# A change to a kernel

A Trainium2 kernel in raw Bass. Each change is traced through the code before it is run; then its result is given, and at the end why.

## The inputs

From the reference program:

~~~python
kernel_name = 'mk_prb_d1_jaxref_r2_d10c29'
_drawn_inputs = setup_inputs
def setup_inputs(seed: int=0):
    np.random.seed(seed)
    _w = jnp.asarray
    def _L0_attn_setup():
        import jax, jax.numpy as jnp
        import numpy as np
        B, S, D, H = (4, 1024, 512, 16)
        HD = D // H
        key = jax.random.key(seed)
        ks = jax.random.split(key, 5)
        s = 1.0 / np.sqrt(D)
        return {'x': jax.random.normal(ks[0], (B, S, D), dtype=jnp.float32), 'W_attn': jax.random.normal(ks[1], (D, 3 * D), dtype=jnp.float32) * s, 'b_attn': jnp.zeros((3 * D,), dtype=jnp.float32), 'W_proj': jax.random.normal(ks[2], (D, D), dtype=jnp.float32) * s, 'b_proj': jnp.zeros((D,), dtype=jnp.float32)}
    _L0_attn_in = _L0_attn_setup()
    def _L0_ffn_setup():
        import jax, jax.numpy as jnp
        import numpy as np
        BLOCK = 16
        _GRID = jnp.array([0.0, 0.5, 1.0, 1.5, 2.0, 3.0, 4.0, 6.0], dtype=jnp.float32)
        _MID = jnp.array([0.25, 0.75, 1.25, 1.75, 2.5, 3.5, 5.0], dtype=jnp.float32)
        def fp4_quant_dequant(x):
            shape = x.shape
            xb = x.reshape(shape[:-1] + (shape[-1] // BLOCK, BLOCK))
            scale = jnp.max(jnp.abs(xb), axis=-1, keepdims=True) / 6.0
            scale = jnp.maximum(scale, jnp.float32(1e-12))
            xn = xb / scale
            idx = jnp.searchsorted(_MID, jnp.abs(xn))
            q = _GRID[idx] * jnp.sign(xn) * scale
            return q.reshape(shape)
        def fp4_linear(x, w):
            xq = fp4_quant_dequant(x)
            wq = fp4_quant_dequant(w)
            return jnp.einsum('bsk,nk->bsn', xq, wq)
        key = jax.random.key(seed)
        k1, k2, k3, k4 = jax.random.split(key, 4)
        H, I = (512, 1408)
        x = jax.random.normal(k1, (4, 2048, H), dtype=jnp.float32)
        w_gate = jax.random.normal(k2, (I, H), dtype=jnp.float32) * 0.02
        w_up = jax.random.normal(k3, (I, H), dtype=jnp.float32) * 0.02
        w_down = jax.random.normal(k4, (H, I), dtype=jnp.float32) * 0.02
        return {'x': x, 'w_gate': w_gate, 'w_up': w_up, 'w_down': w_down}
    _L0_ffn_in = _L0_ffn_setup()
    _d = {'L0_attn_x': _L0_attn_in['x'], 'L0_attn_W_attn': _L0_attn_in['W_attn'], 'L0_attn_b_attn': _L0_attn_in['b_attn'], 'L0_attn_W_proj': _L0_attn_in['W_proj'], 'L0_attn_b_proj': _L0_attn_in['b_proj'], 'L0_ffn_w_gate': _L0_ffn_in['w_gate'], 'L0_ffn_w_up': _L0_ffn_in['w_up'], 'L0_ffn_w_down': _L0_ffn_in['w_down']}
    _x0 = _d['L0_attn_x']
    _d['L0_attn_x'] = jax.random.normal(jax.random.fold_in(jax.random.key(seed), 1), (8, 1024, 512), dtype=_x0.dtype)
    del _x0
    return _d
def setup_inputs(seed=0):
    import zlib
    import numpy as np
    out = dict(_drawn_inputs(seed))
    spreads = {'L0_attn_b_attn': (0.0, 0.1), 'L0_attn_b_proj': (0.0, 0.1)}
    factors = {}
    for name, (base, spread) in spreads.items():
        noise = np.random.default_rng([zlib.crc32(name.encode()), seed]).standard_normal(out[name].shape)
        drawn = base * np.exp(spread * noise) if base else spread * noise
        out[name] = jnp.asarray(drawn.astype(out[name].dtype))
    for name, factor in factors.items():
        out[name] = (out[name] * factor).astype(out[name].dtype)
    return out
~~~

## The kernel

This version passes the check below. Parts that the changes do not touch are left out, as marked.

~~~python
from contextlib import ExitStack
import concourse.bass as bass
from concourse import mybir
P = 128
ALU = mybir.AluOpType
ACT = mybir.ActivationFunctionType
AX = mybir.AxisListType
F32 = mybir.dt.float32
F32R = mybir.dt.float32r
BF16 = mybir.dt.bfloat16
HEADS = 16
EPS = 1e-5
# ... lines 13 to 17 left out
def attention(nc, x, w_attn, b_attn, w_proj, b_proj, qk_scratch, ones_scratch, inv_scratch, acc, norm_stats):
    B, S, D = x.shape
    HD = D // HEADS
    KC = D // P
    ST = S // P
    HG = P // HD
    G = HEADS // HG
    PAIRS = HEADS // 2
    HP = 2 * HD
    QC = 512
    NQ = S // QC
    PER = QC // P
    NQK = 2 * G * NQ
    SCALE = float(HD) ** -0.5
    KS = 3 * HD
    KM = KS + 2
    UNITS = [(c, kt, max(0, kt * P - c * QC)) for c in reversed(range(NQ)) for kt in range((c + 1) * PER)]
    NU = len(UNITS)
    ENDS = [i + 1 for i, (c, kt, _) in enumerate(UNITS) if kt == (c + 1) * PER - 1]
    ST_RING, PT_RING, SLOTS, XR = 3, 3, 4, 4
    TILES = 2 * ST
    TILE = [(h, q) for h in range(2) for t in range(ST // 2) for q in (ST - 1 - t, t)]
    SHARE = [2 if off == 0 else 1 if off < QC - P else 0 for _, _, off in UNITS]
    M_UNIT = ENDS[0] - 1
    EARLY = sum(SHARE[M_UNIT + 1:])
    INV_UNIT = 4
    assert sum(SHARE) == TILES and SHARE[M_UNIT] == 0
# ... lines 45 to 54 stand in the diff
            return ctx.enter_context(nc.sbuf_tensor(name, shape, dt))
        def sem(name):
            return ctx.enter_context(nc.semaphore(name))
        wa = sb("wa", [P, 2, KC, 3 * D], F32R)
        wp = sb("wp", [P, KC, D])
        bqk = sb("bqk", [P, 2 * G])
        bv = sb("bv", [P, D])
        bp = sb("bp", [P, D])
        xs = sb("xs", [P, XR, D])
        st6 = sb("st6", [P, 2, 6])
        mv = sb("mv", [P, ST, 2])
        arena = sb("arena", [P, 2, KC, S], F32R)
# ... lines 67 to 72 left out
        yt = sb("yt", [P, G, S])
        ysum = sb("ysum", [P, NQ, QC])
        den = sb("den", [P, 2 * S // P])
        inv = sb("inv", [P, 2 * S // P])
        res = sb("res", [P, 2, D])
        ob = sb("ob", [P, 2, D])
# ... lines 79 to 83 left out
        eps = sb("eps", [P, 1])
        carrier = sb("carrier", [P, 1])
        mhalf = sb("mhalf", [P, 1])
        ps_dense = ctx.enter_context(nc.psum_tensor("ps_dense", [P, 2, 512], F32))
        ps_s = ctx.enter_context(nc.psum_tensor("ps_s", [P, S], F32))
        ps_st = ctx.enter_context(nc.psum_tensor("ps_st", [P, ST_RING, 512], F32))
        ps_y = ctx.enter_context(nc.psum_tensor("ps_y", [P, QC], F32))
# ... lines 91 to 96 left out
        x_in = [sem(f"a_x_in{i}") for i in range(XR)]
        bn_part = sem("a_bn_part")
        bn_tile = sem("a_bn_tile")
        var_eps = sem("a_var_eps")
        rstd = sem("a_rstd")
        normed = sem("a_normed")
        kept = sem("a_kept")
        d_full = sem("a_d_full")
        t_hi, t_lo = sem("a_t_hi"), sem("a_t_lo")
        qk_hi, qk_lo = sem("a_qk_hi"), sem("a_qk_lo")
        qk_out = [sem(f"a_qk_out{i}") for i in range(2)]
        v_done = sem("a_v_done")
        stack_in = [sem(f"a_stack_in{i}") for i in range(SLOTS)]
# ... lines 110 to 116 left out
        pv_done = sem("a_pv_done")
        y_copy = sem("a_y_copy")
        den_in = sem("a_den_in")
# ... lines 120 to 125 stand in the diff
        o_sum = sem("a_o_sum")
        o_out = [sem(f"a_o_out{i}") for i in range(2)]
# ... lines 128 to 134 stand in the diff
        def w_stage(k):
            return flat_pt[:, (k % 2) * 3 * D:(k % 2 + 1) * 3 * D]
        def stack(p):
            s = p % SLOTS
            return stack01[:, s] if s < 2 else arena[:, s - 2]
        def bank(kind, i):
            return ps_dense[:, DN[kind, i] % 2]
        def y_rows(p):
            o = p * 2 % HG * HD
            return o, HP - o
# ... lines 145 to 157 stand in the diff
            for k in range(KC):
                if k >= 2:
                    sp.wait_ge(w_lo, k - 1)
                sp.dma_start(w_stage(k), w_attn[k * P:(k + 1) * P, :]).then_inc(w_load[k % 2], DMA)
            sp.dma_start(wp[:, :, :], w_proj.rearrange("(k p) n -> p k n", p=P)).then_inc(b_load, DMA)
            sp.dma_start(bqk[:, :], b_attn[0:2 * D].rearrange("(g p) -> p g", p=P),
                         allow_slow_non_contiguous=True).then_inc(b_load, DMA)
            sp.dma_start(bv[:, :], b_attn[2 * D:3 * D].unsqueeze(0).to_broadcast([P, D])).then_inc(b_load, DMA)
            sp.dma_start(bp[:, :], b_proj.unsqueeze(0).to_broadcast([P, D])).then_inc(b_load, DMA)
            for s in LOOPED:
                sp.sem_inc(s, ONE)
# ... lines 169 to 187 stand in the diff
                        sp.dma_start(stack(p)[KS + j:KS + j + 1, 0:2].rearrange("o h (t n) -> o h t n", t=ST).bitcast(F32),
                                     mr[:, j].bitcast(F32)).then_inc(m_in, DMA)
# ... lines 190 to 212 stand in the diff
                    for h in range(2):
                        for n in range(NQ):
                            first = (h * S + UNITS[ENDS[n] - 1][0] * QC) // den.shape[1]
# ... lines 216 to 224 stand in the diff
                for p in range(PAIRS):
                    if p:
                        invert(p - 1)
                    if p + 1 < PAIRS:
# ... lines 229 to 236 stand in the diff
            pool.memset(identb[:, :], 0.0)
            pool.memset(causal[:, :], 0.0)
            pool.memset(mx[:, :, :], 0.0)
            pool.memset(causal_t[:, :], 0.0).then_inc(zeroed, 1)
            pool.memset(eps[:, :], EPS)
            pool.memset(mhalf[:, :], -0.5)
# ... lines 243 to 247 left out
            pool.affine_select(out=causal[:, :], in_=causal[:, :], compare_op=ALU.is_ge, fill=MASKED,
                               base=0, pattern=[[-1, P]], channel_multiplier=1)
            pool.affine_select(out=causal_t[:, :], in_=causal_t[:, :], compare_op=ALU.is_ge, fill=MASKED,
# ... lines 251 to 262 stand in the diff
                for t in range(2):
# ... lines 264 to 277 stand in the diff
                dve.wait_ge(w_hi, k + 1)
# ... lines 279 to 297 stand in the diff
                    nc.vector.tensor_tensor(arena[:, 1, :, cols], bank("T", t).rearrange("p (k n) -> p k n", k=KC),
                                            arena[:, 0, :, cols].bitcast(F32), ALU.subtract).then_inc(t_lo, 1)
                def row_max(p, n):
                    h, q = TILE[n]
                    dve.wait_ge(s_full, ONE + b * PAIRS * TILES + p * TILES + n + 1)
                    nc.vector.tensor_reduce(mx[:, p % 2, h * ST + q:h * ST + q + 1], scores_bank(p, n)[:, 0:(q + 1) * P], axis=AX.X,
                                            op=ALU.max, negate=True).then_inc(s_max, 1)
                def split_max(p):
                    dve.wait_ge(m_full, ONE + b * PAIRS + p + 1)
                    dve.wait_ge(m_in, ONE + b * PAIRS * 2 * DMA + p * 2 * DMA)
                    nc.vector.tensor_copy(mr[:, 0], ps_s[0:TILES, 0:P]).then_inc(m_hi, 1)
                    dve.wait_ge(m_hi, ONE + b * PAIRS + p + 1)
                    nc.vector.tensor_tensor(mr[:, 1], ps_s[0:TILES, 0:P], mr[:, 0].bitcast(F32),
                                            ALU.subtract).then_inc(m_lo, 1)
                def leave(p, n):
# ... lines 313 to 352 stand in the diff
                    for u in range(NU):
                        tiles = beside(p, u)
                        for n in tiles[:1]:
                            row_max(*n)
                        if u in ENDS:
                            leave(p, ENDS.index(u))
                        if u == 0 and p:
                            leave(p - 1, NQ - 1)
                        for n in tiles[1:]:
                            row_max(*n)
                        if u == M_UNIT and p + 1 < PAIRS:
# ... lines 364 to 373 stand in the diff
                act.wait_ge(w_load[k % 2], (k // 2 + 1) * DMA)
                nc.scalar.activation(wa[:, 0, k], w_stage(k), ACT.Copy).then_inc(w_hi, 1)
# ... lines 376 to 396 stand in the diff
                    for h in range(2):
                        act.wait_ge(st_full, ONE + b * PAIRS * NU * 2 + 2 * w + h + 1)
# ... lines 399 to 409 stand in the diff
        def _(pe):
            pe.wait_ge(w_lo, KC)
            pe.wait_ge(b_load, 4 * DMA)
            pe.wait_ge(consts, 2)
            with pe.Fori(0, B) as b:
                def emptied(kind, i):
                    n = DN[kind, i] - 2
                    if n < 0:
                        pe.wait_ge(o_sum, ONE + b * ST)
                        return
                    k, j = DENSE[n]
# ... lines 421 to 431 stand in the diff
                    out = scores_bank(p, n)
                    if n == 0:
# ... lines 434 to 441 stand in the diff
                    for k0 in range(0, keys, 512):
                        k1 = min(k0 + 512, keys)
                        last = nc.tensor.matmul(out[:, k0:k1], qs, stack(p)[0:KS, 2 + h, k0:k1], start=True,
# ... lines 445 to 453 stand in the diff
                def transposed_scores(p, u):
                    c, kt, off = UNITS[u]
                    for h in range(2):
                        w = (p * NU + u) * 2 + h
                        pe.wait_ge(st_exp, ONE + b * PAIRS * NU * 2 + max(w - ST_RING + 1, 0))
                        out = ps_st[:, w % ST_RING, 0:QC - off]
                        diagonal = kt >= c * PER
                        last = nc.tensor.matmul(out, stack(p)[0:KM, 2 + h, kt * P:(kt + 1) * P],
                                                stack(p)[0:KM, h, c * QC + off:(c + 1) * QC], start=True,
                                                stop=not diagonal)
                        if diagonal:
                            last = nc.tensor.matmul(out[:, 0:P], identb[:, :], causal_t[:, :], start=False, stop=True)
# ... lines 466 to 504 stand in the diff
                    p, u = divmod(w, NU)
                    tiles = beside(p, u)
                    if u == 0:
                        pe.wait_ge(m_in, ONE + b * PAIRS * 2 * DMA + (p + 1) * 2 * DMA)
                    transposed_scores(p, u)
                    for n in tiles[:1]:
                        scores(*n)
                    if w:
                        times_v(*divmod(w - 1, NU))
                    for n in tiles[1:]:
                        scores(*n)
# ... lines 516 to 526 stand in the diff
    N, D = x.shape
    F = w_gate.shape[0]
    KC, FC = D // P, F // P
# ... lines 530 to 535 left out
    DMA = 16
    ONE = 1
    with ExitStack() as ctx:
        def sb(name, shape, dt=F32):
            return ctx.enter_context(nc.sbuf_tensor(name, shape, dt))
        def sem(name):
            return ctx.enter_context(nc.semaphore(name))
# ... lines 543 to 560 left out
        ps = ctx.enter_context(nc.psum_tensor("f_ps", [P, 3, 2, 512], F32))
        ps_o = ctx.enter_context(nc.psum_tensor("f_ps_o", [P, D], F32))
# ... lines 563 to 569 left out
        x_in, a_in, o_out = sem("f_x_in"), sem("f_a_in"), sem("f_o_out")
# ... lines 571 to 586 left out
        def quantise(chain, base, src, t, d, a, sc, scaled, absed, abs_value, done):
            step = [0]
            def link(ins):
                step[0] += 1
                ins.then_inc(chain, 1)
                nc.vector.wait_ge(chain, base + step[0])
# ... lines 593 to 596 left out
            nc.vector.tensor_tensor(blocks(t), blocks(src), wide(sc[:, 2]), ALU.mult).then_inc(scaled, 1)
            nc.vector.wait_ge(absed, abs_value)
            link(nc.vector.scalar_tensor_tensor(out=d, in0=a, scalar=1.5 * ROUND, in1=t, op0=ALU.max, op1=ALU.add))
            nc.vector.scalar_tensor_tensor(out=d, in0=a, scalar=1.5 * ROUND, in1=d, op0=ALU.max,
                                           op1=ALU.subtract).then_inc(done[0], 1)
            nc.vector.wait_ge(done[0], done[1])
            nc.vector.tensor_tensor(blocks(t), blocks(d), wide(sc[:, 1]), ALU.mult).then_inc(done[2], 1)
        x_d, h_d, w_d = sem("f_x_d"), sem("f_h_d"), sem("f_w_d")
        block = ctx.enter_context(nc.Block())
        def parts(cols):
# ... lines 607 to 609 left out
        def _(sp):
            sp.sem_inc(w_t, ONE)
            sp.sem_inc(w_lo, ONE)
            with sp.Fori(0, FC) as j:
                for gu, w in enumerate((w_gate, w_up)):
                    sp.wait_ge(w_t, ONE + j * 2 + gu)
                    sp.dma_start(h[:, 0:D], w[bass.ds(j * P, P), :]).then_inc(w_in, DMA)
            with sp.Fori(0, DR) as j:
                sp.wait_ge(w_t, ONE + j + 2 * FC)
                sp.dma_start(h[:, :], w_down[bass.ds(j * P, P), :]).then_inc(w_in, DMA)
            def load_x(t):
                sp.dma_start(xt[:, :], x[bass.ds(t * P, P), :]).then_inc(x_in, DMA)
            def load_acc(t):
                sp.dma_start(at[:, :], acc[bass.ds(t * P, P), :]).then_inc(a_in, DMA)
            def store(t):
                sp.wait_ge(o_add, t + 1)
                sp.dma_start(out[bass.ds(t * P, P), :], ot[:, :]).then_inc(o_out, DMA)
# ... lines 627 to 640 left out
            sp.wait_ge(o_out, NT * DMA)
        @block.gpsimd
        def _(pool):
# ... lines 644 to 658 left out
        def _(dve):
            def one(w, j, first, some, tile):
                cols = D if w < 2 else F
# ... lines 662 to 664 left out
                for n, (f, k) in enumerate(some):
                    dst = out_of(w, j, f, k)
                    dve.wait_ge(w_hi, first + n + 1)
                    nc.vector.tensor_tensor(dst(1), ps[:, n, 0, 0:k * P].rearrange("p (k n) -> p k n", k=k),
                                            dst(0).bitcast(F32), ALU.subtract).then_inc(w_lo, 1)
            weight_tiles(dve, one)
            def quantise_x(t):
                dve.wait_ge(x_in, t * DMA + DMA)
                if not isinstance(t, int) or t:
                    dve.wait_ge(xt_lo, t)
                nc.vector.tensor_scalar(xd[:, :], xt[:, :], norm_stats[:, bass.ds(t, 1), 0], norm_stats[:, bass.ds(t, 1), 1],
                                        ALU.subtract, ALU.mult).then_inc(x_n, 1)
# ... lines 677 to 683 left out
            def times_up(t, c):
                f, n = CH[c]
                dve.wait_ge(s_done, t * 3 + c + 1)
                nc.vector.tensor_tensor(h[:, f:f + n], silu[:, c, 0:n], ps[:, [0, 1, 1][c], 1, 0:n],
                                        ALU.mult).then_inc(h_mul, 1)
# ... lines 689 to 694 left out
            def low_of_x(t):
                dve.wait_ge(xt_hi, t + 1)
                nc.vector.tensor_tensor(xqt[:, 1], ps[:, 2, 0].rearrange("p (k n) -> p k n", k=KC),
                                        xqt[:, 0].bitcast(F32), ALU.subtract).then_inc(xt_lo, 1)
            def add(t):
                dve.wait_ge(a_in, t * DMA + DMA)
                dve.wait_ge(o_full, t + 1)
                if not isinstance(t, int) or t:
                    dve.wait_ge(o_out, t * DMA)
                nc.vector.tensor_tensor(ot[:, :], ps_o[:, :], at[:, :], ALU.add).then_inc(o_add, 1)
            def step(t, first=False, second=False, last=False):
                if not first:
                    quantise_h(t - 1)
                times_up(t, 0)
                times_up(t, 1)
                if not first and not second:
                    add(t - 2)
                if not first:
                    low_of_h(t - 1, 0)
                    low_of_h(t - 1, 1)
                if not last:
                    quantise_x(t + 1)
                times_up(t, 2)
                if not last:
                    low_of_x(t + 1)
# ... lines 720 to 757 left out
            def high_of_x(t):
                act.wait_ge(xt_full, t + 1)
                nc.scalar.activation(xqt[:, 0], ps[:, 2, 0].rearrange("p (k n) -> p k n", k=KC), ACT.Copy).then_inc(xt_hi, 1)
            def step(t, first=False, last=False):
                if not first:
                    abs_h(t - 1)
                silu_of(t, 0)
                silu_of(t, 1)
                if not first:
                    high_of_h(t - 1, 0)
                    high_of_h(t - 1, 1)
                if not last:
                    abs_x(t + 1)
                silu_of(t, 2)
                if not last:
                    high_of_x(t + 1)
# ... lines 774 to 794 left out
            def transpose_x(t):
                pe.wait_ge(x_q, t + 1)
                for k in range(KC):
                    last = nc.tensor.transpose(ps[:, 2, 0, k * P:(k + 1) * P], xq[:, k * P:(k + 1) * P], ident[:, :])
                last.then_inc(xt_full, 1)
# ... lines 800 to 820 left out
            def step(t, first=False, second=False, last=False):
                pe.wait_ge(xt_lo, t + 1)
                if not first:
                    pe.wait_ge(ht_lo, t * 2 - 2)
                gate_up(t, 0)
                if not first:
                    pe.wait_ge(h_mul, t * 3)
                gate_up(t, 1)
                if not first:
                    pe.wait_ge(h_q, t)
                    transpose_h(t - 1, 0)
                    pe.wait_ge(h_mul, t * 3 + 1)
                    transpose_h(t - 1, 1)
                pe.wait_ge(h_mul, t * 3 + 2)
                gate_up(t, 2)
                if first:
                    transpose_x(t + 1)
                else:
                    pe.wait_ge(ht_lo, t * 2)
                    if not second:
                        pe.wait_ge(o_add, t - 1)
                    down(t - 1, next_x=not last)
# ... lines 843 to 856 left out
    B, S, D = x.shape
    groups = D // P
    with ExitStack() as ctx:
        qk_scratch = nc.dram_tensor("qk_scratch", (2, 2, groups, P, S), F32).ap()
        ones_scratch = nc.dram_tensor("ones_scratch", (2, S), F32).ap()
        inv_scratch = nc.dram_tensor("inv_scratch", (2, S), F32).ap()
        acc = nc.dram_tensor("acc_scratch", (B, S, D), F32).ap()
        norm_stats = ctx.enter_context(nc.sbuf_tensor("norm_stats", [P, B * S // P, 2], F32))
# ... lines 865 to 875 left out
    arrays, args = {}, []
# ... lines 877 to 885 left out
~~~

## The check

Each version is built for the chip and then run in the instruction-level simulator with its race detector on. The run must end, and the outputs must be finite and agree with the reference within bounds. A version can fail by a data race, a semaphore race, a deadlock, NaN or inf, wrong values, a read of memory that it has not written, or a refusal by the build. The simulator fills memory that was never written with NaN and refuses most reads of bytes that still belong to an earlier tile.

## Change 1, to the kernel above

~~~diff
--- before.py
+++ after.py
@@ -45,10 +45,18 @@
     def beside(p, u):
         first = TILES + EARLY + p * TILES + sum(SHARE[:u])
         return [divmod(n, TILES) for n in range(first, first + SHARE[u]) if n < PAIRS * TILES]
-    DENSE = [("T", t) for t in range(ST)] + [("QK", i) for i in range(NQK)] + [("V", t) for t in range(ST)]
-    DENSE += [("P", t) for t in range(ST)]
+    AHEAD = 2 * NQ
+    QK = [(g, r, c) for c in range(NQ) for g in range(AHEAD // 2) for r in range(2)]
+    QK += [(g, r, c) for g in range(AHEAD // 2, G) for r in range(2) for c in range(NQ)]
+    GROUP0 = max(i for i, (g, _, _) in enumerate(QK) if g == 0) + 1
+    OUT = [*range(ST // 2, ST), *range(ST // 2)]
+    PROJ = """QK0 QK1 QK2 T4 QK3 T5 V0 T6 V1 T7 V2 QK4 QK5 V3 QK6 QK7 QK8 QK9
+              V4 QK10 QK11 V5 QK12 QK13 QK14 QK15 V6 V7""".split()
+    PROJ = [(use.rstrip("0123456789"), int(use.lstrip("TQKV"))) for use in PROJ]
+    DENSE = [("T", t) for t in range(XR)] + PROJ + [("P", k) for k in range(ST)]
     DN = {use: i for i, use in enumerate(DENSE)}
     ND = len(DENSE)
+    assert NQ == 2 and XR == PER and AHEAD == ST - XR and len(QK) == NQK and len(PROJ) == NQK + ST + ST - XR
     assert ND % 2 == 0 and (PAIRS * NU * 2) % ST_RING == 0 and (PAIRS * NU) % PT_RING == 0
     with ExitStack() as ctx:
         def sb(name, shape, dt=F32):
@@ -120,6 +128,7 @@
         inverted = sem("a_inverted")
         inv_out = sem("a_inv_out")
         inv_in = sem("a_inv_in")
+        last_inverted = sem("a_last_inverted")
         y_div = sem("a_y_div")
         res_in = [sem(f"a_res_in{i}") for i in range(2)]
         o_res = sem("a_o_res")
@@ -128,7 +137,7 @@
         ONE = 1
         LOOPED = [*x_in, bn_part, bn_tile, var_eps, rstd, normed, kept, d_full, t_hi, t_lo, qk_hi, qk_lo, *qk_out,
                   v_done, *stack_in, s_full, s_max, m_full, m_hi, m_lo, m_in, st_full, st_exp, pv_done, y_copy, den_in, inverted,
-                  inv_out, inv_in, y_div, *res_in, o_res, o_sum, *o_out]
+                  last_inverted, inv_out, inv_in, y_div, *res_in, o_res, o_sum, *o_out]
         DMA = 16
         LOADS = 7
         flat_pt = pt[:, :, :, :].rearrange("p r h n -> p (r h n)")
@@ -145,13 +154,18 @@
         def over_heads():
             return stage[:, 0].rearrange("p a n -> p (a n)")
         def scores_bank(p, n):
-            return ps_s[:, :] if p == 0 or n % 2 == 0 else ps_dense[:, :, :].rearrange("p a n -> p (a n)")
+            return ps_s[:, :] if p == 0 or n % 2 == 0 else ps_dense[:, 0]
+        def y_bank(n):
+            return ps_dense[:, 1] if n == 0 else ps_y[:, :]
         def filled(eng, b, kind, i):
             eng.wait_ge(d_full, ONE + b * ND + DN[kind, i] + 1)
-        def score_steps():
-            return {use: n for n, use in enumerate(DENSE[ST + NQK - ST:ST + NQK + ST])}
-        FIRST = score_steps()
-        assert len(FIRST) == TILES
+        AMID = {use: n for n, use in enumerate(PROJ[-2 - TILES // 2:-2])}
+        NEEDS = {("QK", i): (c + 1) * PER for i, (_, _, c) in enumerate(QK)}
+        NEEDS.update({("V", t): t + 1 for t in range(ST)})
+        def batches(eng, body):
+            with eng.Fori(0, B - 1) as b:
+                body(b, False)
+            body(B - 1, True)
         block = ctx.enter_context(nc.Block())
         @block.sync
         def _(sp):
@@ -169,19 +183,23 @@
             sp.wait_ge(consts, 1)
             sp.dma_start(ones_scratch.rearrange("o (t n) -> (o t) n", n=HD), ones[0:2 * S // HD, :]).then_inc(ones_out, DMA)
             sp.wait_ge(ones_out, DMA)
-            with sp.Fori(0, B) as b:
-                for t in range(ST):
-                    sp.wait_ge(t_hi, ONE + b * ST + max(t - XR + 1, 0))
-                    sp.dma_start(xs[:, t % XR], x[b, t * P:(t + 1) * P, :]).then_inc(x_in[t % XR], DMA)
-                def load(p):
+            def load_x(b, t):
+                sp.wait_ge(t_hi, ONE + b * ST + max(t - XR + 1, 0))
+                sp.dma_start(xs[:, t % XR], x[b, t * P:(t + 1) * P, :]).then_inc(x_in[t % XR], DMA)
+            for t in range(XR):
+                load_x(0, t)
+            def body(b, last):
+                for t in range(XR, ST):
+                    load_x(b, t)
+                def stack_loads(p):
                     g, o = p * 2 // HG, p * 2 % HG * HD
-                    for r, parts in ((0, (0, 1, 0)), (1, (0, 0, 1))):
-                        for j, part in enumerate(parts):
-                            sp.dma_start(stack(p)[j * HD:(j + 1) * HD, 2 * r:2 * r + 2].bitcast(F32),
-                                         qk_scratch[r, part, g, o:o + HP].rearrange("(h d) n -> d h n", h=2))\
-                              .then_inc(stack_in[p % SLOTS], DMA)
-                    sp.dma_start(stack(p)[KS:KM, 2:4].bitcast(F32),
-                                 ones_scratch.unsqueeze(1).to_broadcast([2, 2, S])).then_inc(stack_in[p % SLOTS], DMA)
+                    loads = [(stack(p)[j * HD:(j + 1) * HD, 2 * r:2 * r + 2],
+                              qk_scratch[r, part, g, o:o + HP].rearrange("(h d) n -> d h n", h=2))
+                             for r, parts in ((0, (0, 1, 0)), (1, (0, 0, 1))) for j, part in enumerate(parts)]
+                    loads.append((stack(p)[KS:KM, 2:4], ones_scratch.unsqueeze(1).to_broadcast([2, 2, S])))
+                    return [(p, *load) for load in loads]
+                def load(p, dst, src):
+                    sp.dma_start(dst.bitcast(F32), src).then_inc(stack_in[p % SLOTS], DMA)
                 def maxima(p):
                     sp.wait_ge(m_lo, ONE + b * PAIRS + p + 1)
                     for j in range(2):
@@ -190,23 +208,27 @@
                 loaded = sp.snap(ONE + b * (PAIRS // SLOTS) * LOADS * DMA)
                 for s in range(SLOTS):
                     sp.wait_ge(stack_in[s], loaded)
-                for i in range(NQK):
-                    g, r, c = i // (2 * NQ), i // NQ % 2, i % NQ
+                waiting = stack_loads(0) + stack_loads(1)
+                for i, (g, r, c) in enumerate(QK):
                     sp.wait_ge(qk_lo, ONE + b * NQK + i + 1)
                     sp.dma_start(qk_scratch[r, :, g, :, c * QC:(c + 1) * QC].rearrange("l p n -> p l n"),
                                  stage[:, i % 2].bitcast(F32)).then_inc(qk_out[i % 2], DMA)
-                    if i == 2 * NQ - 1:
-                        sent = sp.snap(ONE + b * (NQK // 2) * DMA + NQ * DMA)
+                    if i == GROUP0:
+                        sent = sp.snap(ONE + b * (NQK // 2) * DMA + GROUP0 // 2 * DMA)
                         for h in range(2):
                             sp.wait_ge(qk_out[h], sent)
-                        load(0)
-                        load(1)
+                    if i >= GROUP0:
+                        for _ in range(3):
+                            if waiting:
+                                load(*waiting.pop(0))
+                assert not waiting
                 maxima(0)
                 sent = sp.snap(ONE + b * (NQK // 2) * DMA + (NQK // 2) * DMA)
                 for h in range(2):
                     sp.wait_ge(qk_out[h], sent)
                 for p in range(2, SLOTS):
-                    load(p)
+                    for args in stack_loads(p):
+                        load(*args)
                 def invert(p):
                     o, d = y_rows(p)
                     sp.wait_ge(y_copy, ONE + b * PAIRS * NQ + (p + 1) * NQ)
@@ -216,9 +238,9 @@
                             sp.dma_start(den[first:first + QC // den.shape[1], :],
                                          ysum[d + h * HD:d + h * HD + 1, n].rearrange("o (a k) -> o a k", k=den.shape[1]))\
                               .then_inc(den_in, DMA)
-                    sp.wait_ge(inverted, ONE + b * PAIRS + p + 1)
+                    sp.wait_ge(inverted, ONE + b * (PAIRS - 1) + p + 1)
                     sp.dma_start(inv_scratch.rearrange("h (a k) -> (h a) k", k=den.shape[1]), inv[:, :]).then_inc(inv_out, DMA)
-                    sp.wait_ge(inv_out, ONE + b * PAIRS * DMA + (p + 1) * DMA)
+                    sp.wait_ge(inv_out, ONE + b * (PAIRS - 1) * DMA + (p + 1) * DMA)
                     for h in range(2):
                         sp.dma_start(over_heads()[o + h * HD:o + (h + 1) * HD].bitcast(F32),
                                      inv_scratch[h:h + 1, :].to_broadcast([HD, S])).then_inc(inv_in, DMA)
@@ -229,8 +251,12 @@
                         maxima(p + 1)
                     if p + SLOTS < PAIRS:
                         sp.wait_ge(st_exp, ONE + b * PAIRS * NU * 2 + (p + 1) * NU * 2)
-                        load(p + SLOTS)
-                invert(PAIRS - 1)
+                        for args in stack_loads(p + SLOTS):
+                            load(*args)
+                    if p + 2 == PAIRS and not last:
+                        for t in range(XR):
+                            load_x(b + 1, t)
+            batches(sp, body)
         @block.gpsimd
         def _(pool):
             pool.memset(ident[:, :], 0.0)
@@ -251,12 +277,16 @@
                                base=0, pattern=[[1, P]], channel_multiplier=-1).then_inc(consts, 1)
             pool.wait_ge(consts, 2)
             pool.wait_ge(b_load, 4 * DMA)
-            with pool.Fori(0, B) as b:
-                for t in range(ST):
-                    pool.wait_ge(bn_tile, ONE + b * ST + t + 1)
-                    nc.gpsimd.tensor_tensor(mv[:, t, 1:2], mv[:, t, 1:2], eps[:, :], ALU.add).then_inc(var_eps, 1)
-                    pool.wait_ge(var_eps, ONE + b * ST + t + 1)
-                    nc.gpsimd.tensor_tensor(mv[:, t, 1:2], mv[:, t, 1:2], mhalf[:, :], ALU.pow).then_inc(rstd, 1)
+            def inv_std(b, t):
+                pool.wait_ge(bn_tile, ONE + b * ST + t + 1)
+                nc.gpsimd.tensor_tensor(mv[:, t, 1:2], mv[:, t, 1:2], eps[:, :], ALU.add).then_inc(var_eps, 1)
+                pool.wait_ge(var_eps, ONE + b * ST + t + 1)
+                nc.gpsimd.tensor_tensor(mv[:, t, 1:2], mv[:, t, 1:2], mhalf[:, :], ALU.pow).then_inc(rstd, 1)
+            for t in range(XR):
+                inv_std(0, t)
+            def body(b, last):
+                for t in range(XR, ST):
+                    inv_std(b, t)
                 def x_and_bias(t):
                     pool.wait_ge(res_in[t % 2], ONE + b * (ST // 2) * DMA + (t // 2 + 1) * DMA)
                     nc.gpsimd.tensor_tensor(res[:, t % 2], res[:, t % 2], bp[:, :], ALU.add).then_inc(o_res, 1)
@@ -264,14 +294,24 @@
                     x_and_bias(t)
                 for p in range(PAIRS):
                     g, (o, _) = p * 2 // HG, y_rows(p)
-                    pool.wait_ge(inv_in, ONE + b * PAIRS * 2 * DMA + (p + 1) * 2 * DMA)
+                    direct = p == PAIRS - 1
+                    if not direct:
+                        pool.wait_ge(inv_in, ONE + b * (PAIRS - 1) * 2 * DMA + (p + 1) * 2 * DMA)
                     for n in range(NQ):
                         c = UNITS[ENDS[n] - 1][0]
                         cols = slice(c * QC, (c + 1) * QC)
-                        nc.gpsimd.tensor_tensor(yt[o:o + HP, g, cols], ysum[o:o + HP, n],
-                                                over_heads()[o:o + HP, cols].bitcast(F32), ALU.mult).then_inc(y_div, 1)
+                        if direct:
+                            pool.wait_ge(last_inverted, ONE + b * NQ + n + 1)
+                        by = ob[o:o + HP, n] if direct else over_heads()[o:o + HP, cols].bitcast(F32)
+                        nc.gpsimd.tensor_tensor(yt[o:o + HP, g, cols], ysum[o:o + HP, n], by, ALU.mult).then_inc(y_div, 1)
+                    if p == PAIRS - 2 and not last:
+                        pool.wait_ge(y_div, ONE + b * PAIRS * NQ + (p + 1) * NQ)
+                        for t in range(XR):
+                            inv_std(b + 1, t)
+                pool.wait_ge(y_div, ONE + b * PAIRS * NQ + PAIRS * NQ)
                 for t in range(2, ST):
                     x_and_bias(t)
+            batches(pool, body)
         @block.vector
         def _(dve):
             for k in range(KC):
@@ -279,19 +319,23 @@
                 nc.vector.tensor_tensor(wa[:, 1, k], w_stage(k), wa[:, 0, k].bitcast(F32), ALU.subtract).then_inc(w_lo, 1)
             dve.wait_ge(b_load, 4 * DMA)
             dve.wait_ge(consts, 2)
-            with dve.Fori(0, B) as b:
-                def stats(t):
-                    dve.wait_ge(x_in[t % XR], ONE + b * (ST // XR) * DMA + (t // XR + 1) * DMA)
-                    nc.vector.bn_stats(st6[:, t % 2], xs[:, t % XR]).then_inc(bn_part, 1)
-                    if t == 0:
-                        dve.wait_ge(kept, ONE + b)
-                    dve.wait_ge(bn_part, ONE + b * ST + t + 1)
-                    nc.vector.memset(carrier[:, :], 0.0)
-                    nc.vector.bn_aggr(mv[:, t], st6[:, t % 2]).then_inc(bn_tile, 1)
-                def norm(t):
-                    dve.wait_ge(rstd, ONE + b * ST + t + 1)
-                    nc.vector.tensor_scalar(xs[:, t % XR], xs[:, t % XR], mv[:, t, 0:1], mv[:, t, 1:2],
-                                            ALU.subtract, ALU.mult).then_inc(normed, 1)
+            def stats(b, t):
+                dve.wait_ge(x_in[t % XR], ONE + b * (ST // XR) * DMA + (t // XR + 1) * DMA)
+                nc.vector.bn_stats(st6[:, t % 2], xs[:, t % XR]).then_inc(bn_part, 1)
+                if t == 0:
+                    dve.wait_ge(kept, ONE + b)
+                dve.wait_ge(bn_part, ONE + b * ST + t + 1)
+                nc.vector.memset(carrier[:, :], 0.0)
+                nc.vector.bn_aggr(mv[:, t], st6[:, t % 2]).then_inc(bn_tile, 1)
+            def norm(b, t):
+                dve.wait_ge(rstd, ONE + b * ST + t + 1)
+                nc.vector.tensor_scalar(xs[:, t % XR], xs[:, t % XR], mv[:, t, 0:1], mv[:, t, 1:2],
+                                        ALU.subtract, ALU.mult).then_inc(normed, 1)
+            for t in range(XR):
+                stats(0, t)
+            for t in range(XR):
+                norm(0, t)
+            def body(b, last):
                 def low_of_x(t):
                     dve.wait_ge(t_hi, ONE + b * ST + t + 1)
                     cols = slice(t * P, (t + 1) * P)
@@ -313,40 +357,52 @@
                     if n == 0:
                         dve.wait_ge(y_div, ONE + b * PAIRS * NQ + p * NQ)
                     dve.wait_ge(pv_done, ONE + b * PAIRS * NU + p * NU + ENDS[n])
-                    nc.vector.tensor_copy(ysum[:, n], ps_y[:, :]).then_inc(y_copy, 1)
+                    nc.vector.tensor_copy(ysum[:, n], y_bank(n)).then_inc(y_copy, 1)
+                def invert_last(n):
+                    o, d = y_rows(PAIRS - 1)
+                    dve.wait_ge(o_out[n], ONE + b * (ST // 2) * DMA)
+                    dve.wait_ge(y_copy, ONE + b * PAIRS * NQ + (PAIRS - 1) * NQ + n + 1)
+                    nc.vector.reciprocal(ob[o:o + HP, n], ysum[d:d + HP, n]).then_inc(last_inverted, 1)
                 def invert(p):
-                    dve.wait_ge(den_in, ONE + b * PAIRS * 2 * NQ * DMA + (p + 1) * 2 * NQ * DMA)
+                    dve.wait_ge(den_in, ONE + b * (PAIRS - 1) * 2 * NQ * DMA + (p + 1) * 2 * NQ * DMA)
                     nc.vector.reciprocal(inv[:, :], den[:, :]).then_inc(inverted, 1)
-                def add(t):
-                    dve.wait_ge(o_out[t % 2], ONE + b * (ST // 2) * DMA + (t // 2) * DMA)
-                    dve.wait_ge(o_res, ONE + b * ST + t + 1)
-                    filled(dve, b, "P", t)
-                    nc.vector.tensor_tensor(ob[:, t % 2], bank("P", t), res[:, t % 2], ALU.add).then_inc(o_sum, 1)
-                stats(0)
-                for t in range(ST):
-                    if t + 1 < ST:
-                        if t + 1 >= XR:
-                            low_of_x(t + 1 - XR)
-                        stats(t + 1)
-                    norm(t)
-                for t in range(ST - XR, ST):
-                    low_of_x(t)
-                dve.wait_ge(rstd, ONE + b * ST + ST)
-                nc.vector.tensor_copy(norm_stats[:, bass.ds(b * ST, ST), :], mv[:, :, :]).then_inc(kept, 1)
-                for i in range(NQK):
-                    g, r = i // (2 * NQ), i // NQ % 2
+                def add(k):
+                    if k >= 2:
+                        dve.wait_ge(o_out[k % 2], ONE + b * (ST // 2) * DMA + (k // 2) * DMA)
+                    if k == 1:
+                        dve.wait_ge(y_div, ONE + b * PAIRS * NQ + PAIRS * NQ)
+                    dve.wait_ge(o_res, ONE + b * ST + k + 1)
+                    filled(dve, b, "P", k)
+                    nc.vector.tensor_tensor(ob[:, k % 2], bank("P", k), res[:, k % 2], ALU.add).then_inc(o_sum, 1)
+                def low_of_qk(i):
+                    g, r, c = QK[i]
                     dve.wait_ge(qk_hi, ONE + b * NQK + i + 1)
                     nc.vector.scalar_tensor_tensor(out=stage[:, i % 2, 1], in0=bank("QK", i),
                                                    scalar=bqk[:, r * G + g:r * G + g + 1],
                                                    in1=stage[:, i % 2, 0].bitcast(F32), op0=ALU.add,
                                                    op1=ALU.subtract).then_inc(qk_lo, 1)
-                    if ("QK", i) in FIRST:
-                        row_max(0, FIRST["QK", i])
-                for t in range(ST):
+                def v_of(t):
                     filled(dve, b, "V", t)
                     nc.vector.tensor_tensor(v[:, t], bank("V", t), bv[:, :], ALU.add).then_inc(v_done, 1)
-                    row_max(0, FIRST["V", t])
-                split_max(0)
+                def keep():
+                    dve.wait_ge(rstd, ONE + b * ST + ST)
+                    nc.vector.tensor_copy(norm_stats[:, bass.ds(b * ST, ST), :], mv[:, :, :]).then_inc(kept, 1)
+                aside = {("QK", 0): [(stats, b, 4)], ("QK", 1): [(norm, b, 4), (stats, b, 5)],
+                         ("QK", 2): [(norm, b, 5), (stats, b, 6)], ("QK", 3): [(norm, b, 6), (stats, b, 7)],
+                         ("V", 0): [(norm, b, 7), (keep,)]}
+                for t in range(XR):
+                    low_of_x(t)
+                for use in PROJ:
+                    kind, i = use
+                    if use in AMID:
+                        row_max(0, 2 * AMID[use])
+                    {"T": low_of_x, "QK": low_of_qk, "V": v_of}[kind](i)
+                    if use in AMID:
+                        row_max(0, 2 * AMID[use] + 1)
+                    for step, *args in aside.get(use, []):
+                        step(*args)
+                    if use == PROJ[-3]:
+                        split_max(0)
                 for n in range(EARLY):
                     row_max(1, n)
                 for p in range(PAIRS):
@@ -364,10 +420,18 @@
                             split_max(p + 1)
                         if u == INV_UNIT and p:
                             invert(p - 1)
+                        if p == PAIRS - 1 and not last:
+                            if u < XR:
+                                stats(b + 1, u)
+                            if u == M_UNIT:
+                                for t in range(XR):
+                                    norm(b + 1, t)
+                invert_last(0)
                 leave(PAIRS - 1, NQ - 1)
-                invert(PAIRS - 1)
-                for t in range(ST):
-                    add(t)
+                invert_last(1)
+                for k in range(ST):
+                    add(k)
+            batches(dve, body)
         @block.scalar
         def _(act):
             for k in range(KC):
@@ -376,21 +440,28 @@
             act.wait_ge(w_lo, KC)
             act.wait_ge(b_load, 4 * DMA)
             with act.Fori(0, B) as b:
-                for t in range(ST):
+                def high_of_x(t):
                     filled(act, b, "T", t)
                     nc.scalar.activation(arena[:, 0, :, t * P:(t + 1) * P],
                                          bank("T", t).rearrange("p (k n) -> p k n", k=KC), ACT.Copy).then_inc(t_hi, 1)
-                for i in range(NQK):
-                    g, r = i // (2 * NQ), i // NQ % 2
+                for t in range(XR):
+                    high_of_x(t)
+                for kind, i in PROJ:
+                    if kind == "T":
+                        high_of_x(i)
+                    if kind != "QK":
+                        continue
+                    g, r, _ = QK[i]
                     act.wait_ge(qk_out[i % 2], ONE + b * (NQK // 2) * DMA + (i // 2) * DMA)
                     filled(act, b, "QK", i)
                     nc.scalar.activation(stage[:, i % 2, 0], bank("QK", i), ACT.Identity,
                                          bias=bqk[:, r * G + g:r * G + g + 1]).then_inc(qk_hi, 1)
-                def load(t):
-                    act.wait_ge(o_sum, ONE + b * ST + max(t - 1, 0))
-                    act.dma_start(res[:, t % 2], x[b, t * P:(t + 1) * P, :]).then_inc(res_in[t % 2], DMA)
-                for t in range(2):
-                    load(t)
+                def load(k):
+                    t = OUT[k]
+                    act.wait_ge(o_sum, ONE + b * ST + max(k - 1, 0))
+                    act.dma_start(res[:, k % 2], x[b, t * P:(t + 1) * P, :]).then_inc(res_in[k % 2], DMA)
+                for k in range(2):
+                    load(k)
                 for w in range(PAIRS * NU):
                     off = UNITS[w % NU][2]
                     act.wait_ge(pv_done, ONE + b * PAIRS * NU + max(w - PT_RING + 1, 0))
@@ -399,11 +470,11 @@
                         nc.scalar.activation(pt[:, w % PT_RING, h, 0:QC - off],
                                              ps_st[:, (2 * w + h) % ST_RING, 0:QC - off], ACT.Exp,
                                              scale=SCALE).then_inc(st_exp, 1)
-                for t in range(ST):
-                    act.wait_ge(o_sum, ONE + b * ST + t + 1)
-                    act.dma_start(acc[b, t * P:(t + 1) * P, :], ob[:, t % 2]).then_inc(o_out[t % 2], DMA)
-                    if t + 2 < ST:
-                        load(t + 2)
+                for k, t in enumerate(OUT):
+                    act.wait_ge(o_sum, ONE + b * ST + k + 1)
+                    act.dma_start(acc[b, t * P:(t + 1) * P, :], ob[:, k % 2]).then_inc(o_out[k % 2], DMA)
+                    if k + 2 < ST:
+                        load(k + 2)
             for i in range(2):
                 act.wait_ge(o_out[i], ONE + B * (ST // 2) * DMA)
         @block.tensor
@@ -421,11 +492,15 @@
                     s, per = {"T": (t_lo, ST), "QK": (qk_lo, NQK), "V": (v_done, ST),
                               "P": (o_sum, ST)}[k]
                     pe.wait_ge(s, ONE + b * per + j + 1)
-                def split_product(out, left, right):
+                def split_product(use, left, right):
                     terms = [(k, lh, rh) for k in range(KC) for lh, rh in ((0, 0), (0, 1), (1, 0))]
                     for n, (k, lh, rh) in enumerate(terms):
-                        last = nc.tensor.matmul(out, left(lh, k), right(rh, k), start=n == 0, stop=n == len(terms) - 1)
+                        if n == len(terms) // 2 and use in AMID:
+                            scores(0, 2 * AMID[use])
+                        last = nc.tensor.matmul(bank(*use), left(lh, k), right(rh, k), start=n == 0, stop=n == len(terms) - 1)
                     last.then_inc(d_full, 1)
+                    if use in AMID:
+                        scores(0, 2 * AMID[use] + 1)
                 def scores(p, n):
                     h, q = TILE[n]
                     keys = (q + 1) * P
@@ -434,8 +509,6 @@
                         pe.wait_ge(stack_in[p % SLOTS], ONE + b * (PAIRS // SLOTS) * LOADS * DMA
                                    + (p // SLOTS + 1) * LOADS * DMA)
                         pe.wait_ge(m_lo, ONE + b * PAIRS + p)
-                    if (p, n) == (1, 1):
-                        pe.wait_ge(v_done, ONE + b * ST + ST)
                     pe.wait_ge(s_max, ONE + b * PAIRS * TILES + p * TILES + max(n - 1, 0) if p else
                                ONE + b * PAIRS * TILES + n)
                     qs = stack(p)[0:KS, h, q * P:(q + 1) * P]
@@ -445,9 +518,6 @@
                                                 stop=k1 < keys)
                     last = nc.tensor.matmul(out[:, q * P:keys], identb[:, :], causal[:, :], start=False, stop=True)
                     last.then_inc(s_full, 1)
-                def first_scores(kind, i):
-                    if (kind, i) in FIRST:
-                        scores(0, FIRST[kind, i])
                 def maxima(p):
                     pe.wait_ge(s_max, ONE + b * PAIRS * TILES + (p + 1) * TILES)
                     nc.tensor.transpose(ps_s[:, 0:P], mx[:, p % 2], ident[:, :]).then_inc(m_full, 1)
@@ -466,39 +536,48 @@
                         last.then_inc(st_full, 1)
                 def times_v(p, u):
                     c, kt, off = UNITS[u]
+                    n = 0 if u < ENDS[0] else 1
                     if kt == 0:
-                        pe.wait_ge(y_copy, ONE + b * PAIRS * NQ + p * NQ + [0, *ENDS].index(u))
+                        pe.wait_ge(y_copy, ONE + b * PAIRS * NQ + max(p * NQ + n - 1, 0))
                     w = p * NU + u
                     pe.wait_ge(st_exp, ONE + b * PAIRS * NU * 2 + 2 * w + 2)
                     o, d = y_rows(p)
                     for h, at in ((0, o), (1, o), (0, d), (1, d)):
                         row = at + h * HD
                         left = v[:, kt, (2 * p + h) * HD:(2 * p + h + 1) * HD] if at == o else ones[:, :]
-                        last = nc.tensor.matmul(ps_y[row:row + HD, off:QC], left,
+                        last = nc.tensor.matmul(y_bank(n)[row:row + HD, off:QC], left,
                                                 pt[:, w % PT_RING, h, 0:QC - off], start=kt == 0,
                                                 stop=kt == (c + 1) * PER - 1)
                     last.then_inc(pv_done, 1)
-                for t in range(ST):
+                def transpose_x(t):
                     emptied("T", t)
                     pe.wait_ge(normed, ONE + b * ST + t + 1)
                     for k in range(KC):
                         last = nc.tensor.transpose(bank("T", t)[:, k * P:(k + 1) * P],
                                                    xs[:, t % XR, k * P:(k + 1) * P], ident[:, :])
                     last.then_inc(d_full, 1)
-                for i in range(NQK):
-                    g, r, c = i // (2 * NQ), i // NQ % 2, i % NQ
-                    emptied("QK", i)
-                    if i < NQ:
-                        pe.wait_ge(t_lo, ONE + b * ST + (c + 1) * PER)
-                    split_product(bank("QK", i), lambda l, k: wa[:, l, k, r * D + g * P:r * D + (g + 1) * P],
-                                  lambda l, k: arena[:, l, k, c * QC:(c + 1) * QC])
-                    first_scores("QK", i)
-                for t in range(ST):
-                    emptied("V", t)
-                    split_product(bank("V", t), lambda l, k: arena[:, l, k, t * P:(t + 1) * P],
-                                  lambda l, k: wa[:, l, k, 2 * D:3 * D])
-                    first_scores("V", t)
-                maxima(0)
+                for t in range(XR):
+                    transpose_x(t)
+                split = 0
+                for use in PROJ:
+                    kind, i = use
+                    if kind == "T":
+                        transpose_x(i)
+                        continue
+                    emptied(*use)
+                    if NEEDS[use] > split:
+                        split = NEEDS[use]
+                        pe.wait_ge(t_lo, ONE + b * ST + split)
+                    if kind == "QK":
+                        g, r, c = QK[i]
+                        split_product(use, lambda l, k: wa[:, l, k, r * D + g * P:r * D + (g + 1) * P],
+                                      lambda l, k: arena[:, l, k, c * QC:(c + 1) * QC])
+                    else:
+                        split_product(use, lambda l, k: arena[:, l, k, i * P:(i + 1) * P],
+                                      lambda l, k: wa[:, l, k, 2 * D:3 * D])
+                    if use == PROJ[-3]:
+                        maxima(0)
+                pe.wait_ge(v_done, ONE + b * ST + ST)
                 for n in range(EARLY):
                     scores(1, n)
                 for w in range(PAIRS * NU):
@@ -516,11 +595,12 @@
                     if u == M_UNIT and p + 1 < PAIRS:
                         maxima(p + 1)
                 times_v(PAIRS - 1, NU - 1)
-                pe.wait_ge(y_div, ONE + b * PAIRS * NQ + PAIRS * NQ)
-                for t in range(ST):
-                    emptied("P", t)
+                for k, t in enumerate(OUT):
+                    emptied("P", k)
+                    if k % PER == 0:
+                        pe.wait_ge(y_div, ONE + b * PAIRS * NQ + (PAIRS - 1) * NQ + k // PER + 1)
                     for g in range(G):
-                        last = nc.tensor.matmul(bank("P", t), yt[:, g, t * P:(t + 1) * P], wp[:, g, :],
+                        last = nc.tensor.matmul(bank("P", k), yt[:, g, t * P:(t + 1) * P], wp[:, g, :],
                                                 start=g == 0, stop=g == G - 1)
                     last.then_inc(d_full, 1)
 def feed_forward(nc, x, w_gate, w_up, w_down, acc, norm_stats, out):
~~~

### Trace

1. Diff hunks in order.
- DENSE becomes T0..T3, PROJ, P0..P7; new QK order, GROUP0, OUT.
- New semaphore `last_inverted`, added to LOOPED.
- `scores_bank` odd tiles shrink to `ps_dense[:, 0]`; `y_bank(0)` is `ps_dense[:, 1]`; AMID and NEEDS replace FIRST; `batches` peels off the last batch.
- SP: x prefetch for the next batch; stack loads as lists, trickled between the qk stores; pair 7 loses its `invert`.
- Pool: `inv_std` prefetch; pair 7 divides by `ob` rows.
- DVE: stats and norm prefetch, `invert_last`, PROJ order, `split_max(0)` moved inside PROJ.
- ACT: PROJ and OUT order.
- PE: scores inside `split_product`, new `times_v` bank, `maxima(0)` moved inside PROJ, `v_done` wait, P order.

2. Constants: ST=8, G=4, PAIRS=8, NQ=2, PER=4, NQK=16. UNITS has 12 entries, ENDS=[8,12], SHARE=[2,2,2,2,2,1,1,0,2,1,1,0], sum 16, M_UNIT=7, EARLY=4. QK0..3 are c=0 of groups 0 and 1, QK4..7 are c=1 of the same, and QK8..15 are groups 2 and 3. Group 0 holds i=0,1,4,5, so GROUP0=6. PROJ has 28 entries and ND=4+28+8=40, so the assertions hold. `PROJ[-10:-2]` is V4 QK10 QK11 V5 QK12 QK13 QK14 QK15, which fills AMID 0..7. `PROJ[-3]` is QK15.

3. Can the interleaved front deadlock? SP issues x4..x7 after t_hi reaches 1..4, all from the leading T0..T3. DVE runs stats(4) after QK0 and norm(4) after QK1; PE wants T4 after QK2. Likewise norm(5) follows QK2 before T5, norm(6) follows QK3 before T6, and norm(7) follows V0 before T7. NEEDS makes QK0 wait for four split tiles and QK4 for eight, and T7 precedes QK4 in PROJ. No cycle.

4. Can the mid-product scores lock? PE for use n: half the product, scores(0,2n), the rest, d_full, scores(0,2n+1). Scores m waits for m row maxima. DVE does row_max(2n), the low part of the use, then row_max(2n+1). At QK10 (n=1) PE wants row_max(1), which needs V4 filled and scores(0,1) issued; both precede. The scores go to `ps_s`, a different bank from the open product, so no accumulation bits are shared. It proceeds.

5. Is the `qk_out` wait at i=6 satisfiable by the wrong store? Store 6 is already in flight on `qk_out[0]`, and the wait asks for 3*16 more than the base. The Trainium skill's DMA page warns that two DMAs in flight on one semaphore can satisfy an earlier count. But store 6 waited for qk_lo 7, hence for ACT's `act.wait_ge(qk_out[i % 2], ... (i // 2) * DMA)` with i//2=3, met when only stores 0, 2 and 4 had been issued. The level was reached before store 6 existed. `qk_out[1]` has only stores 1, 3, 5. Closed by that ACT line.

6. Trickled loads: 7 per pair, 14 in all, three per i from i=6 to 10. They write stack 0 and 1, which is `stack01`, and read group 0 of the scratch, whose four stores finished. Earlier readers of these slots (pairs 4 and 5 of the previous batch) precede QK0 of this batch on PE, which SP sees through qk_lo. Sound.

7. What protects stack 2 and 3? `return stack01[:, s] if s < 2 else arena[:, s - 2]`, so pair 2 writes `arena[:, 0]` and pair 3 `arena[:, 1]`. SP runs:
`maxima(0)`, which waits `m_lo` at ONE + b*PAIRS + 1;
the wait for all eight stores on each `qk_out`;
`for p in range(2, SLOTS): for args in stack_loads(p): load(*args)`.
Does that follow every reader of the arena? In the removed PE code `maxima(0)` stood after the whole V loop, so `m_full` and then `m_lo` implied that V0..V7 had finished. Now PE runs `if use == PROJ[-3]: maxima(0)`, directly after QK15, then V6 and V7. Both read `arena[:, l, k, i * P:(i + 1) * P]`, columns 768:896 and 896:1024 of both halves and all four k.

8. Following the chain for b=0: QK15's last matmul increments d_full; scores(0,15) follows; ACT and DVE make qk_hi and qk_lo 16; row_max(0,15) supplies the sixteenth s_max; the transpose raises `m_full`; DVE runs `split_max(0)` and raises `m_lo` before its own `v_of(6)`. SP sees `m_lo`, sends two maxima rows, sees qk_out complete, and issues load(2). Nothing there counts d_full of V6 or V7, or `v_done`. The new `pe.wait_ge(v_done, ...)` is on PE, after V7, and constrains only PE. `split_max`'s `m_in` wait refers to no V work either.

9. Is overlap of addresses real? Load(2) writes rows 0:96 of `arena[:, 0]`, its index range 0:4 in halves 0:2 and 2:4, and rows 96:98 in 2:4 only, over all S columns. V6 reads all 128 partitions, every k, columns 768:896 of half 0. The bytes coincide. V6 and V7 are 24 matmuls of 512 columns, issued just while this chain runs, and no semaphore orders them before the DMA writes. This is an unordered write against a read, in every batch. If the DMA lands early, v tiles 6 and 7 are also wrong.

10. Remaining places. Odd tiles have q=t, at most 3, so keys are at most 512 and fit `ps_dense[:, 0]`; `y_bank(0)` is the other bank. EARLY scores wait for `v_done`, so both banks have been read.

11. P0 uses bank 0, P1 bank 1. The `y_div` wait at k=0 implies `last_inverted`, and so DVE's copy of `y_bank(0)` and all row maxima. P4 needs the second y_div. OUT puts c=1 tiles first, matching UNITS.

12. `invert_last`: o=64, d=0; the reciprocal reads ysum rows 0:64 and writes ob rows 64:128. Its wait on `o_out` covers the earlier stores of ob. add(0) overwrites ob after P0, which needs the first y_div; add(1) waits for all y_div. Ordered.

13. Prefetch: load_x(b+1,t) waits for all eight t_hi; stats(b+1,0) waits for `kept` of batch b, protecting mv. Counts for inverted, inv_out, inv_in and den_in all fall to PAIRS-1 per batch consistently. These hold.

14. Weighing: one fault, the missing order between the V6/V7 matmuls and the stack 2/3 loads into the arena. It follows from the semaphores on any schedule, so the race detector should meet it in the first batch, before any comparison of values. Wrong values are the lesser alternative. The forecast is a data race.

Verdict before the run: it fails with a data race (chance of passing: 6 in 100).

### Result

The version failed with a data race.

~~~text
RaceCondition: Single-core race (core 0)
WRITE(arena) without proper synchronization with prior op READ(arena) which is PE instruction #339, but this WRITE is only synchronized with PE instructions through #337. The current op is SDMA packets on HWDGE queue of SP (qSPDynamicHW) engines 0,1,2,3,4,5,6,7,8,9,10,11,12,13,14,15 (#49 on engine 0).
Prior Instruction I-4267 :  PE Matmult out=[dt.float32@ps_dense_set:[[1024, 128], [1, 512]]] in=[dt.float32r@wa_set+7168:[[12288, 128], [1, 512]], dt.float32r@arena_set+768:[[8192, 128], [1, 128]]] start_tensor_calc=False stop_tensor_calc=False tile_size=(128, 128) tile_position=(0, 0) 
Current Instruction I-263 :  SP DMACopy wait:S[a_qk_out1]>=R[SP_tmp_259] out=[dt.float32@arena_set:[[8192, 32], [1024, 2], [1, 1024]]] in=[dt.float32@qk_scratch_set+131072:[[1024, 32], [32768, 2], [1, 1024]]] queue=qSPDynamicHW mode=Copy oob_is_err=True cce_op=AluOpType.bypass single_packet=False ant_dge_precooked=True  update:S[a_stack_in2]+=16
~~~

## Trying a fix

Steps 7 to 9 found this. PE #339 is V6's opening matmul, reading arena+768; SP's pair 2 load writes from arena+0 on `a_stack_in2`, synchronized only through PE #337. SP must wait for V7, once, before both arena slots; `v_done` supplies that through DVE's in-order copies.

~~~diff
--- before.py
+++ after.py
@@ -227,4 +227,5 @@
                 for h in range(2):
                     sp.wait_ge(qk_out[h], sent)
+                sp.wait_ge(v_done, ONE + b * ST + ST)
                 for p in range(2, SLOTS):
                     for args in stack_loads(p):
~~~

Eight `v_done` increments per batch follow the filled V banks, so every V read of the arena precedes the loads of pairs 2 and 3. V6 and V7 need nothing from those loads, so no cycle appears. `v_done` is in LOOPED, which supplies ONE; next-batch increments come later on the same DVE. The remaining risk is another fault that the first race hid in the prefetch or the last division. A pass is expected. Chance of passing: 88 in 100.

The patched version passed the check.

The run confirms that the added order satisfies the check; the patched version was not run on a chip. The patch cures the fault and keeps the early `maxima(0)`. It removes the overlap of the arena loads with V6 and V7, which was the fault, and also their overlap with DVE's copies of the results; the copies read no arena, so `filled(sp, b, "V", 7)` could serve instead, untested. The text before the patch calls #339 "V6's opening matmul"; the printed one is V6's second, as `wa_set+7168` is the low half.

## Why change 1 failed

A DMA may overwrite bytes that an engine reads only after waits or explicit drains that cover, directly or through other waits, every earlier engine read of those bytes. Before the change `m_lo` gave that cover, because `maxima(0)` followed the whole V loop on PE. A chip is exposed too: the Trainium skill's architecture overview says engines run in parallel and unsynchronised access to the same memory is a real hazard. Whether values come out wrong there was not tested.

The trace in hindsight. The forecast was right, and for the real cause. Step 7 decided it by asking what `m_lo` had covered before `maxima(0)` moved; steps 8 and 9 carried it to V6 and the shared bytes. The result settles that the missing order is reported before any comparison of values. The pass of the patched version agrees with the closures in steps 3 to 6 and 10 to 13 as far as the simulator checks them.

To carry over. When a step whose semaphore doubles as a "buffer is free" signal is moved earlier in an engine's program, list the reads of that buffer which it used to follow and check that the overwriting DMA is still ordered after each of them, by this or another wait or by an explicit drain.
